# A change to a kernel

A Trainium2 kernel in raw Bass. Each change is traced through the code before it is run; then its result is given, and at the end why.

## The inputs

From the reference program:

~~~python
kernel_name = 'mk_xattn_ffn_d1_seqx_r8_b61e9e'
~~~

The reference program's inputs, by name, type and shape:

~~~text
x: float32 [64, 128, 128]
ctx_1024: float32 [64, 120, 128]
L0_xattn_wq: float32 [128, 128]
L0_xattn_bq: float32 [128]
L0_xattn_wk: float32 [128, 128]
L0_xattn_bk: float32 [128]
L0_xattn_wv: float32 [128, 128]
L0_xattn_bv: float32 [128]
L0_xattn_wo: float32 [128, 128]
L0_xattn_bo: float32 [128]
L0_ffn_gate_w: float32 [8, 128]
L0_ffn_expert_bias: float32 [8]
L0_ffn_w1: float32 [8, 128, 352]
L0_ffn_w2: float32 [8, 352, 128]
L0_ffn_w3: float32 [8, 128, 352]
~~~

## The kernel

This version passes the check below. Parts that the changes do not touch are left out, as marked.

~~~python
from collections import namedtuple
from contextlib import ExitStack
import concourse.bass as bass
from concourse import mybir
F32 = mybir.dt.float32
F32R = mybir.dt.float32r
BF16 = mybir.dt.bfloat16
I32 = mybir.dt.int32
U32 = mybir.dt.uint32
ALU = mybir.AluOpType
ACT = mybir.ActivationFunctionType
AX = mybir.AxisListType
P = 128
HEADS = 16
EPS = 1e-5
def due(n):
    return not isinstance(n, int) or n > 0
def at(step, i, count, first=0):
    if first <= i < count:
        step(i)
def build(nc, x, ctx_in, wqT, bq, wkT, bk, wvT, bv, woT, bo, gateT, ebias, w1, w2, w3, out):
    B, S, D = x.shape
    K = ctx_in.shape[1]
    DH = D // HEADS
    E, _, HID = w1.shape
    T = B * S
    SCALE = float(DH) ** -0.5
    QUADS, PAIRS, HALVES = B // 4, B // 2, 2 * B
    HC = (HID + P - 1) // P
    CHUNK = [min(P, HID - c * P) for c in range(HC)]
    EARLY = QUADS * 3 // 4
    PART = EARLY, QUADS - EARLY
    T_OF = [4 * S * n for n in PART]
    CAP = [n + P for n in T_OF]
    NT_OF = [2 * n // P + E - 1 for n in T_OF]
    NT, NT0 = sum(NT_OF), NT_OF[0]
    assert NT0 <= P
    SPARE = (E - 1) * P
    ROW = D + 1
    NOWHERE = 4 * T
    VW = 32
    B_Q = HEADS
    assert S == P and D == P and HEADS == 16 and DH == 8 and B % 4 == 0
    xs_dram = [nc.dram_tensor(f"expert_rows{i}", [E * n + SPARE, ROW], F32, kind="Internal").ap()
               for i, n in enumerate(CAP)]
    qk_dram = nc.dram_tensor("head_rows", [2, P, 4 * P + 4 * K], F32, kind="Internal").ap()
    nm_dram = nc.dram_tensor("maxima", [2, 2 * B_Q * P], F32, kind="Internal").ap()
    y_dram = [nc.dram_tensor(f"expert_results{i}", [2 * n, D], F32, kind="Internal").ap()
              for i, n in enumerate(T_OF)]
    table_dram = nc.dram_tensor("tile_table", [2, 2, P], I32, kind="Internal").ap()
    with ExitStack() as stack:
        def sb(name, shape, dt=F32):
            return stack.enter_context(nc.sbuf_tensor(name, shape, dt))
        def ps(name, shape, dt=F32):
            return stack.enter_context(nc.psum_tensor(name, shape, dt))
        names = iter(range(10 ** 6))
        def sem(name):
            return stack.enter_context(nc.semaphore(name))
# ... lines 59 to 67 left out
        before = sb("before", [P, P], BF16)
# ... lines 69 to 71 left out
        place_of = sb("place_of", [P, B, 2], I32)
        padding = sb("padding", [P, ROW])
        x_s, c_s = sb("x_s", [P, 3, 2 * D]), sb("c_s", [P, 3, 2 * D])
        x2 = sb("x2", [P, B, D])
# ... lines 76 to 82 left out
        QH, QL, KH, KL = slice(0, 2 * P), slice(2 * P, 4 * P), slice(4 * P, 4 * P + 2 * K), slice(4 * P + 2 * K, 4 * P + 4 * K)
# ... lines 84 to 88 left out
        rden, on, onT = sb("rden", [P, 16, 2]), sb("on", [P, 2, D]), sb("onT", [P, 2 * P])
        xn2, xn2T = sb("xn2", [P, 2, 4, D]), sb("xn2T", [P, 4 * P])
        lmax, ex, esum, rsum = sb("lmax", [P, 4]), sb("ex", [P, 4, E]), sb("esum", [P, 4]), sb("rsum", [P, 4])
        prb, biased = sb("prb", [P, 4, E]), sb("biased", [P, 4, E])
        top, topi = sb("top", [P, 4, 8]), sb("topi", [P, 4, 8], U32)
        chosen = sb("chosen", [P, 2, 5, 2, E], BF16)
        gate_w, gates = sb("gate_w", [P, 4, 2, E]), sb("gates", [P, 2, 4, 2])
        row_of = sb("row_of", [P, 2, 5, E])
        place_w, places = sb("place_w", [P, 4, 2, E]), sb("places", [P, 2, 4, 2], I32)
        rows = sb("rows", [P, 2, 2, ROW])
        second_row = sb("second_row", [P, E])
        region_less = sb("region_less", [P, 2, E])
        upto_e = sb("upto_e", [P, E, E])
        cnt, ntile, jump = sb("cnt", [P, E], I32), sb("ntile", [P, E], I32), sb("jump", [P, E])
        part, upto = sb("part", [P, E, E]), sb("upto", [P, E])
        tvec, passed, skip = sb("tvec", [P, 1]), sb("passed", [P, 1]), sb("skip", [P, 1])
        passes, skips = sb("passes", [P, E]), sb("skips", [P, E])
        tile_col = sb("tile_col", [P, 2, 2], I32)
        ends = sb("ends", [1, 2, E], I32)
        t_exp, t_row = sb("t_exp", [1, 8 + (NT + 3) // 4 * 4], I32), sb("t_row", [1, NT], I32)
        NX = 12
        old_q = qs[:, :, :, :, :, :].rearrange("p r s e b q -> p r (s e b q)").bitcast(F32)
        xs = old_q[:, 2, 0:NX * ROW].rearrange("p (q r) -> p q r", q=NX)
        xsT_h, xsT_l = (qk[:, n, 0:4 * P].rearrange("p (q t) -> p q t", q=4) for n in range(2))
        free = 0
# ... lines 114 to 120 left out
        LG, YB = 4, 4
        both = old_q[:, 0:2, :].rearrange("p r n -> p (r n)").rearrange("p (y g k d) -> p y g k d", y=YB, g=LG, k=2)
        score_b, turned_b = ps("score_b", [P, 2, 512]), ps("turned_b", [P, 2, 512])
        u_b, m_a, m_b, m_c = (ps(n, [P, 512]) for n in ("u_b", "m_a", "m_b", "m_c"))
        h1_b, h3_b = (score_b[:, 0, :], score_b[:, 1, :]), (turned_b[:, 0, :], turned_b[:, 1, :])
        hT_b, y_b = m_a, u_b
        def xT_b(t):
            return score_b[:, 1, t * P:t * P + P] if t < 2 else turned_b[:, 1, 0:P] if t == 2 else m_c[:, 0:P]
        weights, ffn_weights, consts = sem("weights"), sem("ffn_weights"), sem("consts")
        late_weights, cleared_q, cleared_v = sem("late_weights"), sem("cleared_q"), sem("cleared_v")
        ready, bo_p, bo_ready = (sem(n) for n in ("ready", "bo_p", "bo_ready"))
        spare_r, linked = sem("spare_r"), sem("linked")
        weights_h, weights_l = sem("weights_h"), sem("weights_l")
        piece_in = [sem(f"piece_in{n}") for n in range(2)]
        ATTENTION = ("stats1 var1 eps1 mean1 rstd1 shift1 xn xbo T T_e qk qh ql kh kl v v_e S max mT nm_e ST exp PV "
                     "U back rden on onT onT_e O x2 stats2 var2 eps2 mean2 rstd2 shift2 xn2 xn2T xn2T_e logits "
                     "lmax lsub ex esum rsum prb biased top topi chosen gate_w gates pos row_of place_w places "
                     "rows placed").split()
        c = namedtuple("Attention", ATTENTION)(*[sem("a_" + n) for n in ATTENTION])
        x_in, c_in = [sem(f"x_in{n}") for n in range(3)], [sem(f"c_in{n}") for n in range(3)]
        qk_out, nm_out, nm_in = sem("qk_out"), sem("nm_out"), sem("nm_in")
        stacked_q, stacked_k = sem("stacked_q"), sem("stacked_k")
        scat = [sem(f"scat{n}") for n in range(2)]
        table, ended, padded, pad_rows = sem("table"), sem("ended"), sem("padded"), sem("pad_rows")
        counted, table_out = sem("counted"), sem("table_out")
        EXPERTS = "xT xT_h xT_l h act hid hT hT_e y y_e".split()
        f = namedtuple("Experts", EXPERTS)(*[sem("f_" + n) for n in EXPERTS])
        tile_in = [sem(f"tile_in{n}") for n in range(NX)]
        tile_out = [sem(f"tile_out{n}") for n in range(4)]
        y_in = [sem(f"y_in{n}") for n in range(YB)]
        added, total, stored = sem("added"), sem("total"), [sem(f"stored{n}") for n in range(YB)]
        block = stack.enter_context(nc.Block())
        N_WEIGHTS, N_LATE, N_CONSTS, N_READY = 7, 5, 18, 3
        PIECES = 2 * E
        STACK_Q, STACK_K = 16 * 6, 16 * 3
        def piece(n):
            e = n // 2
            cols = slice(e * HID, e * HID + HID)
            return (w1, w1_h[:, cols], w1_l[:, cols], e) if n % 2 == 0 else (w3, w3_h[:, cols], w3_l[:, cols], e)
        def tile(step, t):
            if 0 <= t < NT:
                step(t, t % 4)
        def three_passes(eng, out, lhs, rhs, **where):
            (lh, ll), (rh, rl) = lhs, rhs
            eng.matmul(out, lh, rh, start=True, stop=False, **where)
            eng.matmul(out, lh, rl, start=False, stop=False, **where)
            return eng.matmul(out, ll, rh, start=False, stop=True, **where)
        def settled(eng):
            eng.nop(nofuse=True)
        @block.sync
        def _(eng):
            def load_x(p):
                if due(2 * p - 4): eng.wait_ge(c.xn, 2 * p - 4)
                if due(p - 2): eng.wait_ge(c.xbo, p - 2)
                eng.dma_start(x_s[:, p % 3, :].rearrange("p (b d) -> p b d", b=2),
                              x[2 * p:2 * p + 2, :, :].rearrange("b s d -> s b d")).then_inc(x_in[p % 3], 16)
            def load_c(p):
                if due(p - 2): eng.wait_ge(c.T, p - 2)
                eng.dma_start(c_s[0:K, p % 3, :].rearrange("p (b d) -> p b d", b=2),
                              ctx_in[2 * p:2 * p + 2, :, :].rearrange("b k d -> k b d")).then_inc(c_in[p % 3], 16)
            def write_rows(p):
                eng.wait_ge(c.ql, p + 1)
                eng.wait_ge(c.kl, p + 1)
                if due(p - 1):
                    eng.wait_ge(stacked_q, STACK_Q * (p - 1))
                    eng.wait_ge(stacked_k, STACK_K * (p - 1))
                eng.dma_start(qk_dram[p % 2], qk[:, p % 2, :].bitcast(F32)).then_inc(qk_out, 16)
            def stack_q(p):
                eng.wait_ge(qk_out, 16 * (p + 1))
                if due(4 * p - 8): eng.wait_ge(c.ST, 4 * p - 8)
                eng.wait_ge(cleared_q, min(p + 1, 3))
                parts = qk_dram[p % 2].rearrange("(s x e) c -> e x s c", x=16, e=2)
                for t, cols in enumerate((QH, QL, QH)):
                    for e in range(2):
                        eng.dma_start(qs[4 * e + t:P:8, p % 3, :, e, :, :].rearrange("p s b q -> p s (b q)").bitcast(F32),
                                      parts[e, :, :, cols]).then_inc(stacked_q, 16)
            def stack_k(p):
                eng.wait_ge(qk_out, 16 * (p + 1))
                eng.wait_ge(consts, N_CONSTS)
                if due(4 * p - 8): eng.wait_ge(c.ST, 4 * p - 8)
                parts = qk_dram[p % 2].rearrange("(s x) c -> x s c", x=32)
                for t, cols in enumerate((KH, KH, KL)):
                    eng.dma_start(ks[t:P:4, p % 3, :, :].bitcast(F32), parts[:, :, cols]).then_inc(stacked_k, 16)
            def write_maxima(p):
                eng.wait_ge(c.nm_e, p + 1)
                if due(p - 1): eng.wait_ge(nm_in, 16 * (p - 1))
                eng.dma_start(nm_dram[p % 2].rearrange("(h q) -> h q", q=P), nm_s[:, p % 2, :].bitcast(F32)
                              ).then_inc(nm_out, 16)
            def stack_maxima(p):
                eng.wait_ge(nm_out, 16 * (p + 1))
                if due(4 * p - 8): eng.wait_ge(c.ST, 4 * p - 8)
                eng.dma_start(qs[63:P:64, p % 3, :, :, :, :].rearrange("p s e b q -> p (s e b q)").bitcast(F32),
                              nm_dram[p % 2].rearrange("(a n) -> a n", a=2)).then_inc(nm_in, 16)
            def load_piece(n):
                whole, _, _, e = piece(n)
                if due(n - 1): eng.wait_ge(weights_l, n - 1)
                eng.dma_start(w_in[:, n % 2, :], whole[e, :, :]).then_inc(piece_in[n % 2], 16)
# ... lines 218 to 228 left out
            for dst, src in ((bo_b, bo), (eb_b, ebias)):
                n = src.shape[0]
                eng.dma_start(dst[:, :], src.rearrange("(a n) -> a n", a=1).broadcast_to((P, n))).then_inc(late_weights, 16)
            def later(n):
                if 2 <= n < 2 + HC:
# ... lines 234 to 237 left out
                if 5 <= n < 5 + E - 1:
                    if n == 5:
                        eng.wait_ge(pad_rows, 2)
                    for i in range(2):
                        r = E * CAP[i] + (n - 5) * P
                        eng.dma_start(xs_dram[i][r:r + P, :], padding[:, :]).then_inc(spare_r, 16)
            for n in range(-6, QUADS + 6):
                at(write_rows, 2 * n + 6, PAIRS)
# ... lines 246 to 261 left out
            def pad_ends(i):
                eng.wait_ge(ended, i + 1)
                eng.load(end_rows, ends[0:1, i, :])
                for reg in end_rows:
                    row = bass.RuntimeValue.of_register_unchecked(reg).with_bounds(min_val=0, max_val=E * CAP[i] - P)
                    eng.dma_start(xs_dram[i][bass.ds(row, P), :], padding[:, :]).then_inc(padded, 16)
            def write_table(i):
                n, first = NT_OF[i], NT0 * i
                eng.wait_ge(counted, 2 * (i + 1))
                eng.wait_ge(linked, 1)
                for k in range(2):
                    eng.dma_start(table_dram[i, k].rearrange("(p a) -> p a", a=1), tile_col[:, i, k:k + 1]
                                  ).then_inc(table_out, 16)
                eng.wait_ge(table_out, 32 * (i + 1))
                for k, dst in enumerate((t_row[0:1, first:first + n], t_exp[0:1, 4 + first:4 + first + n])):
                    eng.dma_start(dst, table_dram[i, k:k + 1, 0:n]).then_inc(table, 16)
            def tiles_ready(i):
                for h in range(2):
                    eng.wait_ge(scat[h], 16 * 4 * sum(PART[:i + 1]))
                eng.wait_ge(padded, 16 * E * (i + 1))
                eng.wait_ge(spare_r, 16 * 2 * (E - 1))
                eng.wait_ge(table, 32 * (i + 1))
            def tile_load(t, q):
                i = t >= NT0
                if t == 0: eng.wait_ge(c.ST, HALVES - 8)
                if due(t - NX + 1):
                    eng.wait_ge(f.xT, t - NX + 1)
                    eng.wait_ge(tile_out[q], ((t - NX) // 4 + 1) * 16)
                row = eng.value_load(t_row[0:1, t:t + 1], min_val=0, max_val=E * CAP[i] + SPARE - P)
                eng.dma_start(xs[:, t % NX, :], xs_dram[i][bass.ds(row, P), :]).then_inc(tile_in[t % NX], 16)
            def results_there(i):
                for q in range(4):
                    eng.wait_ge(tile_out[q], 16 * ((sum(NT_OF[:i + 1]) - q + 3) // 4))
            def y_load(n):
                q, i = n % YB, n >= EARLY
                if n < YB: eng.wait_ge(c.ST, HALVES)
                if due(n - YB + 1): eng.wait_ge(total, n - YB + 1)
                first = (n - EARLY * i) * LG
                src = y_dram[i].rearrange("(p b k) d -> p b k d", p=P, k=2)[:, first:first + LG, :, :]
                eng.dma_start(both[:, q, :, :, :], src).then_inc(y_in[q], 16)
            pad_ends(0)
# ... lines 303 to 321 left out
        def _(eng):
            made = [0]
            def const(ins):
                ins.then_inc(consts, 1)
                made[0] += 1
                eng.wait_ge(consts, made[0])
# ... lines 328 to 352 left out
            eng.memset(padding[:, 0:D], 0.0).then_inc(pad_rows, 1)
            eng.memset(padding[:, D:ROW].bitcast(I32), NOWHERE).then_inc(pad_rows, 1)
            def clear_values(p):
                part = v1[:, p * 2 * HEADS * VW:(p + 1) * 2 * HEADS * VW]
                eng.memset(part, 0.0).then_inc(cleared_v, 1)
                eng.wait_ge(cleared_v, 2 * p + 1)
                settled(eng)
                eng.memset(part.rearrange("p (n w) -> p n w", w=VW)[:, :, DH:DH + 1], 1.0).then_inc(cleared_v, 1)
            def rstd(m, var, used, eps, mean, rstd_, shift, mv, ve, mn, rs, sh):
                def run(n):
                    h = n % 2
                    eng.wait_ge(var, m * n + m)
                    if due(m * n - m): eng.wait_ge(used, m * n - m)
                    settled(eng)
                    eng.tensor_scalar(ve[:, h, :], mv[:, h, :, 1], EPS, None, ALU.add).then_inc(eps, 1)
                    eng.tensor_scalar(mn[:, h, :], mv[:, h, :, 0], -1.0, None, ALU.mult).then_inc(mean, 1)
                    eng.wait_ge(eps, n + 1)
                    eng.tensor_tensor(rs[:, h, :], ve[:, h, :], minus_half[:, :].broadcast_to((P, m)),
                                      ALU.pow).then_inc(rstd_, 1)
                    eng.wait_ge(rstd_, n + 1)
                    eng.wait_ge(mean, n + 1)
                    settled(eng)
                    eng.tensor_tensor(sh[:, h, :], mn[:, h, :], rs[:, h, :], ALU.mult).then_inc(shift, 1)
                return run
            def keep_input(p):
                if p == 0:
                    eng.wait_ge(bo_ready, 1)
                eng.wait_ge(x_in[p % 3], 16 * (p // 3 + 1))
                settled(eng)
                eng.tensor_tensor(x2[:, 2 * p:2 * p + 2, :], x_s[:, p % 3, :].rearrange("p (b d) -> p b d", b=2),
                                  bo_sum[:, :].unsqueeze(1).broadcast_to((P, 2, D)), ALU.add).then_inc(c.xbo, 1)
            def gated_rows(b):
                n, u, h = b // 4, b % 4, b % 2
                eng.wait_ge(c.gates, n + 1)
                eng.wait_ge(c.xn2, b + 1)
                if due(b - h): eng.wait_ge(scat[h], 16 * (b - h))
                settled(eng)
                eng.tensor_tensor(rows[:, h, :, 0:D], xn2[:, n % 2, u:u + 1, :].broadcast_to((P, 2, D)),
                                  gates[:, n % 2, u, :].unsqueeze(2).broadcast_to((P, 2, D)), ALU.mult).then_inc(c.rows, 1)
                eng.tensor_copy(rows[:, h, :, D:ROW].bitcast(I32),
                                place_of[:, b:b + 1, :].rearrange("p a k -> p k a")).then_inc(c.placed, 1)
            def send(b, k):
                n, u, h = b // 4, b % 4, b % 2
                if k == 0:
                    eng.wait_ge(c.places, n + 1)
                    eng.wait_ge(c.rows, b + 1)
                    eng.wait_ge(c.placed, b + 1)
                    settled(eng)
                eng.indirect_dma_start(
                    xs_dram[n >= EARLY], bass.IndirectOffsetOnAxis(ap=places[:, n % 2, u, k:k + 1], axis=0),
                    rows[:, h, k, :], None).then_inc(scat[h], 16)
            def scatter(b):
                gated_rows(b)
                send(b, 0)
                send(b, 1)
            rstd1 = rstd(2, c.var1, c.xn, c.eps1, c.mean1, c.rstd1, c.shift1, mv1, ve1, mn1, rs1, sh1)
            rstd2 = rstd(4, c.var2, c.xn2, c.eps2, c.mean2, c.rstd2, c.shift2, mv2, ve2, mn2, rs2, sh2)
            for n in range(-6, QUADS - 2):
                at(keep_input, 2 * n + 9, PAIRS)
                at(keep_input, 2 * n + 10, PAIRS)
                at(rstd1, 2 * n + 10, PAIRS)
                at(clear_values, 2 * n + 10, 4)
                at(scatter, 4 * n - 4, B)
                at(scatter, 4 * n - 3, B)
                at(scatter, 4 * n - 2, B)
                at(scatter, 4 * n - 1, B)
                at(rstd2, n + 1, QUADS)
                at(rstd1, 2 * n + 11, PAIRS)
                at(clear_values, 2 * n + 11, 4)
            def results(t, q):
                i = t >= NT0
                eng.wait_ge(f.y_e, t + 1)
                if t < NX: eng.wait_ge(tile_in[t], 16)
                settled(eng)
                where = xs[:, t % NX, D:ROW].bitcast(I32)
                eng.indirect_dma_start(
                    y_dram[i], bass.IndirectOffsetOnAxis(ap=where, axis=0), y_s[:, q, :], None,
                    bounds_check=2 * T_OF[i] - 1, oob_is_err=False).then_inc(tile_out[q], 16)
            def part_of_sending(n):
                b, part = divmod(n, 3)
                if part == 0:
                    gated_rows(b)
                else:
                    send(b, part - 1)
            for r in range(-2, NT + 2):
                tile(results, r - 2)
                if r == 5:
                    rstd2(QUADS - 1)
                for n, first in ((QUADS - 3, -2), (QUADS - 2, 22), (QUADS - 1, 46)):
                    if r in range(first, first + 24, 2):
                        part_of_sending(12 * n + (r - first) // 2)
        @block.vector
        def _(eng):
            def clear_queries(p):
                eng.memset(qs[:, p, :, :, :, :].bitcast(F32), 0.0).then_inc(cleared_q, 1)
            clear_queries(0)
            eng.wait_ge(weights, 16 * N_WEIGHTS)
            for dst, src in ((wq_p, wq_s), (wk_p, wk_s)):
                eng.tensor_scalar(dst[:, :].rearrange("p (h d e) -> p h e d", e=2, d=DH),
                                  src[:, :].rearrange("p (h e d) -> p h e d", e=2, d=DH),
                                  SCALE if src is wq_s else 1.0, None, ALU.mult).then_inc(ready, 1)
            eng.tensor_scalar(bqs_s[:, :], bq_s[:, :], SCALE, None, ALU.mult).then_inc(ready, 1)
            eng.wait_ge(bo_p, 1)
            eng.tensor_tensor(bo_sum[:, :], bo_b[:, :], m_c[:, 0:D], ALU.add).then_inc(bo_ready, 1)
            def stats1(b):
                p, u = b // 2, b % 2
                eng.wait_ge(x_in[p % 3], 16 * (p // 3 + 1))
                if due(b - 3): eng.wait_ge(c.var1, b - 3)
                settled(eng)
                eng.bn_stats(st1[:, b % 4, :], x_s[:, p % 3, u * D:u * D + D]).then_inc(c.stats1, 1)
            def var1(b):
                p, u = b // 2, b % 2
                eng.wait_ge(c.stats1, b + 1)
                if due(p - 1): eng.wait_ge(c.shift1, p - 1)
                settled(eng)
                eng.bn_aggr(mv1[:, p % 2, u, :], st1[:, b % 4, :]).then_inc(c.var1, 1)
            def low_q(p):
                eng.wait_ge(c.qh, p + 1)
                eng.wait_ge(c.kh, p + 1)
                if due(p - 1): eng.wait_ge(qk_out, 16 * (p - 1))
                eng.scalar_tensor_tensor(out=qk[:, p % 2, QL], in0=m_a[:, 0:2 * P], scalar=bqs_s[:, 0:1],
                                         in1=qk[:, p % 2, QH], op0=ALU.add, op1=ALU.subtract).then_inc(c.ql, 1)
            def low_k(p):
                eng.wait_ge(c.qh, p + 1)
                eng.wait_ge(c.kh, p + 1)
                if due(p - 1): eng.wait_ge(qk_out, 16 * (p - 1))
                eng.scalar_tensor_tensor(out=qk[:, p % 2, KL], in0=m_a[:, 2 * P:2 * P + 2 * K], scalar=bk_s[:, 0:1],
                                         in1=qk[:, p % 2, KH], op0=ALU.add, op1=ALU.subtract).then_inc(c.kl, 1)
            def maxima(g):
                p, u, h = g // 4, g // 2 % 2, g % 2
                eng.wait_ge(c.S, g + 1)
                if due(p - 1): eng.wait_ge(c.mT, p - 1)
                eng.tensor_reduce(nm[:, p % 2, :].rearrange("p (a h n u) -> p a h n u", a=2, h=2, u=2)[:, :, h, :, u],
                                  score_b[:, :, 0:4 * K].rearrange("p a (n k) -> p a n k", k=K),
                                  AX.X, ALU.max, negate=True).then_inc(c.max, 1)
            o_all = m_b[:, :].rearrange("p (t w) -> p t w", w=VW)
            def denominators(m):
                eng.wait_ge(c.back, m + 1)
                if due(m): eng.wait_ge(c.on, m)
                eng.reciprocal(rden[:, :, :], o_all[:, :, DH:2 * DH + 2:DH + 1]).then_inc(c.rden, 1)
            def divide(m):
                eng.wait_ge(c.rden, m + 1)
                if due(m): eng.wait_ge(c.onT, m)
                eng.tensor_tensor(on[:, :, :].rearrange("p b (t j d) -> p (b t) j d", j=2, d=DH),
                                  o_all[:, :, 0:2 * DH + 2].rearrange("p t (j e) -> p t j e", j=2)[:, :, :, 0:DH],
                                  rden[:, :, :].unsqueeze(3).broadcast_to((P, 16, 2, DH)), ALU.mult).then_inc(c.on, 1)
            def residual(m):
                eng.wait_ge(c.O, m + 1)
                eng.wait_ge(c.xbo, m + 1)
                two = x2[:, 2 * m:2 * m + 2, :].rearrange("p b d -> p (b d)")
                eng.tensor_tensor(two, m_c[:, 0:2 * D], two, ALU.add).then_inc(c.x2, 1)
            def stats2(b):
                eng.wait_ge(c.x2, b // 2 + 1)
                if due(b - 3): eng.wait_ge(c.var2, b - 3)
                settled(eng)
                eng.bn_stats(st2[:, b % 4, :], x2[:, b, :]).then_inc(c.stats2, 1)
            def var2(b):
                n, u = b // 4, b % 4
                eng.wait_ge(c.stats2, b + 1)
                if due(n - 1): eng.wait_ge(c.shift2, n - 1)
                settled(eng)
                eng.bn_aggr(mv2[:, n % 2, u, :], st2[:, u, :]).then_inc(c.var2, 1)
            logit = m_b[:, 0:4 * E].rearrange("p (b e) -> p b e", e=E)
            def over_e(a):
                return a.unsqueeze(2).broadcast_to((P, 4, E))
            def logit_max(n):
                eng.wait_ge(c.logits, n + 1)
                if due(n): eng.wait_ge(c.lsub, n)
                eng.tensor_reduce(lmax[:, :], logit, AX.X, ALU.max).then_inc(c.lmax, 1)
            def logit_shift(n):
                eng.wait_ge(c.lmax, n + 1)
                if due(n): eng.wait_ge(c.prb, n)
                eng.tensor_tensor(ex[:, :, :], logit, over_e(lmax[:, :]), ALU.subtract).then_inc(c.lsub, 1)
            def ex_sum(n):
                eng.wait_ge(c.ex, n + 1)
                if due(n): eng.wait_ge(c.rsum, n)
                eng.tensor_reduce(esum[:, :], ex[:, :, :], AX.X, ALU.add).then_inc(c.esum, 1)
            def share(n):
                eng.wait_ge(c.esum, n + 1)
                if due(n): eng.wait_ge(c.prb, n)
                eng.reciprocal(rsum[:, :], esum[:, :]).then_inc(c.rsum, 1)
            def probabilities(n):
                eng.wait_ge(c.rsum, n + 1)
                if due(n): eng.wait_ge(c.gate_w, n)
                eng.tensor_tensor(prb[:, :, :], ex[:, :, :], over_e(rsum[:, :]), ALU.mult).then_inc(c.prb, 1)
            def bias(n):
                eng.wait_ge(c.prb, n + 1)
                if due(n): eng.wait_ge(c.topi, 4 * n)
                eng.tensor_tensor(biased[:, :, :], prb[:, :, :], eb_b[:, :].unsqueeze(1).broadcast_to((P, 4, E)),
                                  ALU.add).then_inc(c.biased, 1)
            def best(b):
                eng.wait_ge(c.biased, b // 4 + 1)
                if due(b - 3): eng.wait_ge(c.topi, b - 3)
                settled(eng)
                eng.max(top[:, b % 4, :], biased[:, b % 4, :]).then_inc(c.top, 1)
            def best_index(b):
                eng.wait_ge(c.top, b + 1)
                if due(b // 4): eng.wait_ge(c.chosen, b // 4)
                settled(eng)
                eng.max_index(topi[:, b % 4, :], top[:, b % 4, :], biased[:, b % 4, :]).then_inc(c.topi, 1)
            def one_hot(n):
                eng.wait_ge(c.topi, 4 * n + 4)
                if due(n - 1): eng.wait_ge(c.pos, n - 1)
                if due(n - 1): eng.wait_ge(c.place_w, n - 1)
                eng.tensor_tensor(
                    chosen[:, n % 2, 0:4, :, :],
                    iota_e[:, :].unsqueeze(1).unsqueeze(1).broadcast_to((P, 4, 2, E)),
                    topi[:, :, 0:2].unsqueeze(3).broadcast_to((P, 4, 2, E)), ALU.is_equal).then_inc(c.chosen, 1)
            def gate_parts(n):
                eng.wait_ge(c.chosen, n + 1)
                if due(n): eng.wait_ge(c.gates, n)
                eng.tensor_tensor(gate_w[:, :, :, :], chosen[:, n % 2, 0:4, :, :],
                                  prb[:, :, :].unsqueeze(2).broadcast_to((P, 4, 2, E)), ALU.mult).then_inc(c.gate_w, 1)
            def gate_sums(n):
                eng.wait_ge(c.gate_w, n + 1)
                if due(4 * n - 4): eng.wait_ge(c.rows, 4 * n - 4)
                eng.tensor_reduce(gates[:, n % 2, :, :], gate_w[:, :, :, :], AX.X, ALU.add).then_inc(c.gates, 1)
            def rank(n):
                h = n % 2
                eng.wait_ge(c.pos, n + 1)
                if due(n): eng.wait_ge(c.row_of, n)
                if due(n - 1): eng.wait_ge(c.place_w, n - 1)
                eng.tensor_tensor(
                    row_of[:, h, :, :], m_b[:, 4 * E:9 * E].rearrange("p (b e) -> p b e", e=E),
                    (second_row[:, :] if n == EARLY else row_of[:, 1 - h, 4, :]).unsqueeze(1).broadcast_to((P, 5, E)),
                    ALU.add).then_inc(c.row_of, 1)
            def place_parts(n):
                h = n % 2
                eng.wait_ge(c.row_of, n + 1)
                if due(n): eng.wait_ge(c.places, n)
                eng.tensor_tensor(place_w[:, :, :, :], chosen[:, h, 0:4, :, :],
                                  row_of[:, h, 0:4, :].unsqueeze(2).broadcast_to((P, 4, 2, E)),
                                  ALU.mult).then_inc(c.place_w, 1)
            def place_sums(n):
                eng.wait_ge(c.place_w, n + 1)
                for h in range(2):
                    if due(n - 1): eng.wait_ge(scat[h], 64 * (n - 1))
                with nc.allow_low_precision(reason="row numbers are whole and below 2**24"):
                    eng.tensor_reduce(places[:, n % 2, :, :], place_w[:, :, :, :], AX.X, ALU.add).then_inc(c.places, 1)
            def low_part(n):
                _, high, low, _ = piece(n)
                eng.wait_ge(weights_h, n + 1)
                eng.tensor_tensor(low, w_in[:, n % 2, :], high, ALU.subtract).then_inc(weights_l, 1)
            made = [0]
            def link(ins):
                ins.then_inc(linked, 1)
                made[0] += 1
                eng.wait_ge(linked, made[0])
            def sums(out, parts):
                link(eng.tensor_reduce(out, parts, AX.X, ALU.add))
            def tile_counts(i):
                last = sum(PART[:i + 1])
                eng.wait_ge(c.row_of, last)
                final = row_of[:, (last - 1) % 2, 4, :]
                eng.tensor_copy(ends[:, i, :], final[0:1, :]).then_inc(ended, 1)
                link(eng.tensor_tensor(cnt[:, :], final, region_less[:, i, :], ALU.subtract))
                link(eng.tensor_scalar(ntile[:, :], cnt[:, :], P.bit_length() - 1, None, ALU.logical_shift_right))
                link(eng.tensor_scalar(jump[:, :], ntile[:, :], -float(P), float(CAP[i]), ALU.mult, ALU.add))
                link(eng.tensor_tensor(part[:, :, :], upto_e[:, :, :],
                                       ntile[:, :].unsqueeze(1).broadcast_to((P, E, E)), ALU.mult))
                sums(upto[:, :], part[:, :, :])
            def tile_rows(i):
                link(eng.tensor_tensor(passes[:, :], tvec[:, :].broadcast_to((P, E)), upto[:, :], ALU.is_ge))
                link(eng.tensor_tensor(skips[:, :], passes[:, :], jump[:, :], ALU.mult))
                sums(skip[:, :], skips[:, :])
                sums(passed[:, :], passes[:, :])
                eng.scalar_tensor_tensor(out=tile_col[:, i, 0:1], in0=tvec[:, :], scalar=float(P),
                                         in1=skip[:, :], op0=ALU.mult, op1=ALU.add).then_inc(counted, 1)
                eng.tensor_scalar(tile_col[:, i, 1:2], passed[:, :], float(E - 1), None, ALU.min).then_inc(counted, 1)
            link(eng.memset(t_exp[:, :], 0))
            for n in range(-6, QUADS - 1):
# ... lines 624 to 683 left out
            def gated(t, q):
                h = q % 2
                eng.wait_ge(f.act, t + 1)
                if due(t - 1): eng.wait_ge(f.hT, t - 1)
                eng.tensor_tensor(hid[:, h, :], h3_b[h][:, 0:HID], act[:, h, :], ALU.mult).then_inc(f.hid, 1)
            def hidden(t, q):
                h = q % 2
                eng.wait_ge(f.hT, t + 1)
                if due(t - 1): eng.wait_ge(f.y, t - 1)
                eng.tensor_copy(hidT[:, h, :, :],
                                hT_b[:, 0:HC * P].rearrange("p (c t) -> p c t", c=HC)).then_inc(f.hT_e, 1)
            def tokens_low(t, q):
                eng.wait_ge(f.xT_h, max(t + 1, 2))
                if t == 0: eng.wait_ge(qk_out, 16 * PAIRS)
                if due(t - 3): eng.wait_ge(f.h, t - 3)
                eng.tensor_tensor(xsT_l[:, q, :], xT_b(t), xsT_h[:, q, :], ALU.subtract).then_inc(f.xT_l, 1)
            def add_up(n):
                q, whole = n % YB, x2[:, n * LG:n * LG + LG, :]
                eng.wait_ge(y_in[q], (n - q) * 4 + 16)
                eng.tensor_tensor(whole, whole, both[:, q, :, 0, :], ALU.add).then_inc(added, 1)
                eng.wait_ge(added, n + 1)
                eng.tensor_tensor(whole, whole, both[:, q, :, 1, :], ALU.add).then_inc(total, 1)
            def place(n):
                rank(n)
                place_parts(n)
                gate_sums(n)
                place_sums(n)
# ... lines 711 to 792 left out
        def _(eng):
            eng.wait_ge(ready, N_READY)
            def normalise1(b):
                p, u = b // 2, b % 2
                eng.wait_ge(c.shift1, p + 1)
                if due(p - 1): eng.wait_ge(c.T, p - 1)
                eng.activation(xn[:, b % 4, :], x_s[:, p % 3, u * D:u * D + D], ACT.Identity,
                               bias=sh1[:, p % 2, u:u + 1], scale=rs1[:, p % 2, u:u + 1]).then_inc(c.xn, 1)
            def inputs(p):
                eng.wait_ge(c.T, p + 1)
                if due(p): eng.wait_ge(c.v, p)
                eng.activation(xcT[:, :], m_a[:, 0:2 * P + 2 * K], ACT.Copy).then_inc(c.T_e, 1)
            def high_q(p):
                eng.wait_ge(c.qk, p + 1)
                if due(p - 1): eng.wait_ge(qk_out, 16 * (p - 1))
                eng.activation(qk[:, p % 2, QH], m_a[:, 0:2 * P], ACT.Identity, bias=bqs_s[:, 0:1]).then_inc(c.qh, 1)
            def high_k(p):
                eng.wait_ge(c.qk, p + 1)
                if due(p - 1): eng.wait_ge(qk_out, 16 * (p - 1))
                eng.activation(qk[:, p % 2, KH], m_a[:, 2 * P:2 * P + 2 * K], ACT.Identity,
                               bias=bk_s[:, 0:1]).then_inc(c.kh, 1)
            def values(p):
                part = 2 * HEADS * VW
                eng.wait_ge(c.v, p + 1)
                eng.wait_ge(cleared_v, min(2 * p + 2, 8))
                if due(4 * p - 12): eng.wait_ge(c.PV, 4 * p - 12)
                eng.activation(
                    v1[0:K, p % 4 * part:p % 4 * part + part].rearrange("k (n w) -> k n w", w=VW)[:, :, 0:DH],
                    m_a[0:K, 0:2 * D].rearrange("k (n d) -> k n d", d=DH), ACT.Copy).then_inc(c.v_e, 1)
            def shifts(p):
                eng.wait_ge(c.mT, p + 1)
                if due(p - 1): eng.wait_ge(nm_out, 16 * (p - 1))
                eng.activation(nm_s[:, p % 2, :], m_c[0:2 * HEADS, 0:P], ACT.Copy).then_inc(c.nm_e, 1)
            def exps(g):
                eng.wait_ge(c.ST, g + 1)
                if due(g - 1): eng.wait_ge(c.PV, g - 1)
                eng.activation(pT[0:K, g % 2 * 1024:g % 2 * 1024 + 1024].rearrange("k (a t) -> k a t", a=2),
                               turned_b[0:K, :, :], ACT.Exp).then_inc(c.exp, 1)
            def context(m):
                eng.wait_ge(c.PV, 4 * m + 4)
                if due(m): eng.wait_ge(c.back, m)
                eng.activation(uT[:, :], u_b[:, :], ACT.Copy).then_inc(c.U, 1)
            def heads(m):
                eng.wait_ge(c.onT, m + 1)
                if due(m): eng.wait_ge(c.O, m)
                eng.activation(onT[:, :], m_c[:, 0:2 * P], ACT.Copy).then_inc(c.onT_e, 1)
            def normalise2(b):
                n, u, h = b // 4, b % 4, b // 4 % 2
                eng.wait_ge(c.shift2, n + 1)
                if due(b - 7): eng.wait_ge(c.rows, b - 7)
                if due(n - 1): eng.wait_ge(c.xn2T, n - 1)
                eng.activation(xn2[:, h, u, :], x2[:, b, :], ACT.Identity, bias=sh2[:, h, u:u + 1],
                               scale=rs2[:, h, u:u + 1]).then_inc(c.xn2, 1)
            def normed(n):
                eng.wait_ge(c.xn2T, n + 1)
                if due(n): eng.wait_ge(c.logits, n)
                eng.activation(xn2T[:, :], m_b[:, :], ACT.Copy).then_inc(c.xn2T_e, 1)
            def router(n):
                eng.wait_ge(c.lsub, n + 1)
                eng.activation(ex[:, :, :], ex[:, :, :], ACT.Exp).then_inc(c.ex, 1)
            def high_part(n):
                _, high, _, _ = piece(n)
                eng.wait_ge(piece_in[n % 2], 16 * (n // 2 + 1))
                eng.activation(high, w_in[:, n % 2, :], ACT.Copy).then_inc(weights_h, 1)
# ... lines 857 to 890 left out
            def tokens_high(t, q):
                eng.wait_ge(f.xT, max(t + 1, 2))
                if t == 0: eng.wait_ge(qk_out, 16 * PAIRS)
                if due(t - 3): eng.wait_ge(f.h, t - 3)
                eng.activation(xsT_h[:, q, :], xT_b(t), ACT.Copy).then_inc(f.xT_h, 1)
            def silu(t, q):
                h = q % 2
                eng.wait_ge(f.h, t + 1)
                if due(t - 1): eng.wait_ge(f.hid, t - 1)
                eng.activation(act[:, h, :], h1_b[h][:, 0:HID], ACT.Silu).then_inc(f.act, 1)
            def result(t, q):
                eng.wait_ge(f.y, t + 1)
                if due(t - q): eng.wait_ge(tile_out[q], (t - q) * 4)
                eng.activation(y_s[:, q, :], y_b[:, 0:D], ACT.Copy).then_inc(f.y_e, 1)
            def store(n):
                eng.wait_ge(total, n + 1)
                dst = out.rearrange("b s d -> s b d")[:, n * LG:n * LG + LG, :]
                eng.dma_start(dst, x2[:, n * LG:n * LG + LG, :]).then_inc(stored[n % YB], 16)
# ... lines 909 to 943 left out
        def _(eng):
            eng.wait_ge(consts, N_CONSTS)
            eng.wait_ge(late_weights, 16 * N_LATE)
            eng.matmul(m_c[:, 0:D], bv_s[:, 0:1].broadcast_to((P, P)), wo_s[:, :],
                       start=True, stop=True).then_inc(bo_p, 1)
            eng.wait_ge(bo_ready, 1)
            def keep_clock_up(n, into=m_c):
                for _ in range(n):
                    eng.matmul(into[:, :], ones[:, :], ones[:, 0:1].broadcast_to((P, 512)), start=True, stop=True)
            def turn_inputs(p):
                eng.wait_ge(c_in[p % 3], 16 * (p // 3 + 1))
                eng.wait_ge(c.xn, 2 * p + 2)
                if due(p): eng.wait_ge(c.v_e, p)
                for u in range(2):
                    eng.transpose(m_a[:, u * P:u * P + P], xn[:, (2 * p + u) % 4, :], ident[:, :])
                for u in range(2):
                    ins = eng.transpose(m_a[:, 2 * P + u * K:2 * P + u * K + K], c_s[0:K, p % 3, u * D:u * D + D],
                                        ident[0:K, 0:K])
                ins.then_inc(c.T, 1)
            def project(p):
                if p == 0:
                    eng.wait_ge(ready, N_READY)
                eng.wait_ge(c.T_e, p + 1)
                eng.matmul(m_a[:, 0:2 * P], wq_p[:, :], xcT[:, 0:2 * P], start=True, stop=True)
                eng.matmul(m_a[:, 2 * P:2 * P + 2 * K], wk_p[:, :], xcT[:, 2 * P:2 * P + 2 * K],
                           start=True, stop=True).then_inc(c.qk, 1)
            def values(p):
                eng.wait_ge(c.ql, p + 1)
                eng.wait_ge(c.kl, p + 1)
                for u in range(2):
                    ins = eng.matmul(m_a[0:K, u * D:u * D + D], xcT[:, 2 * P + u * K:2 * P + u * K + K], wv_s[:, :],
                                     start=True, stop=True)
                ins.then_inc(c.v, 1)
# ... lines 977 to 991 left out
            def turn_maxima(p):
                eng.wait_ge(c.max, 4 * p + 4)
                if p % 2 == 1:
                    if due(p - 2): eng.wait_ge(c.onT_e, p - 2)
                if due(p - 2 - p % 2): eng.wait_ge(c.x2, p - 2 - p % 2)
                eng.transpose(m_c[0:2 * HEADS, 0:P], nm[:, p % 2, :], ident[:, :]).then_inc(c.mT, 1)
# ... lines 998 to 1025 left out
            def turn_back(m):
                eng.wait_ge(c.U, m + 1)
                if due(m): eng.wait_ge(c.on, m)
                if m % 2 == 0:
                    if due(m // 2 - 1): eng.wait_ge(c.lsub, m // 2 - 1)
                else:
                    if due((m - 3) // 2): eng.wait_ge(c.row_of, (m - 3) // 2)
                for a in range(4):
                    ins = eng.transpose(m_b[:, a * P:a * P + P], uT[:, a * P:a * P + P], ident[:, :])
                ins.then_inc(c.back, 1)
            def turn_normed(n):
                eng.wait_ge(c.xn2, 4 * n + 4)
                eng.wait_ge(c.on, min(2 * n + 4, PAIRS))
                if due(n): eng.wait_ge(c.row_of, n)
                for u in range(4):
                    ins = eng.transpose(m_b[:, u * P:u * P + P], xn2[:, n % 2, u, :], ident[:, :])
                ins.then_inc(c.xn2T, 1)
            def logits(n):
                eng.wait_ge(c.xn2T_e, n + 1)
                for u in range(4):
                    ins = eng.matmul(m_b[:, u * E:u * E + E], xn2T[:, u * P:u * P + P], gate_s[:, :],
                                     start=True, stop=True)
                ins.then_inc(c.logits, 1)
# ... lines 1049 to 1060 left out
            def turn_heads(m):
                eng.wait_ge(c.on, m + 1)
                eng.wait_ge(c.nm_e, min(m + 3, PAIRS))
                if due(m): eng.wait_ge(c.x2, m)
                for u in range(2):
                    ins = eng.transpose(m_c[:, u * P:u * P + P], on[:, u, :], ident[:, :])
                ins.then_inc(c.onT, 1)
            def out_proj(m):
                eng.wait_ge(c.onT_e, m + 1)
                eng.wait_ge(c.nm_e, min(m + 4 - m % 2, PAIRS))
                for u in range(2):
                    ins = eng.matmul(m_c[:, u * D:u * D + D], onT[:, u * P:u * P + P], wo_s[:, :],
                                     start=True, stop=True)
                ins.then_inc(c.O, 1)
# ... lines 1075 to 1120 left out
            def expert(t, group):
                return eng.snap(near[t - group + 4], min_val=0, max_val=E - 1)
            def experts(group):
                if group < NT0 <= group + 4:
                    eng.wait_ge(table, 64)
                eng.load(near, t_exp[0:1, group:group + 8])
            def tokens(t, q):
                eng.wait_ge(tile_in[t % NX], 16 * (t // NX + 1))
                if t == 0: eng.wait_ge(c.max, HALVES)
                if t == 2: eng.wait_ge(c.exp, HALVES)
                if t == 3: eng.wait_ge(c.x2, PAIRS)
                if t >= 4: eng.wait_ge(f.xT_l, t)
                eng.transpose(xT_b(t), xs[:, t % NX, 0:D], ident[:, :]).then_inc(f.xT, 1)
            def up(t, q):
                h = q % 2
                eng.wait_ge(f.xT_l, 3 if t == 1 else t + 1)
                if due(t - 1): eng.wait_ge(f.hid, t - 1)
                e = expert(t, t - q)
                tok = xsT_h[:, q, :], xsT_l[:, q, :]
                cols = bass.ds(e * HID, HID)
                three_passes(eng, h1_b[h][:, 0:HID], tok, (w1_h[:, cols], w1_l[:, cols]))
                three_passes(eng, h3_b[h][:, 0:HID], tok, (w3_h[:, cols], w3_l[:, cols])).then_inc(f.h, 1)
            def turn_hidden(t, q):
                h = q % 2
                eng.wait_ge(f.hid, t + 1)
                if due(t): eng.wait_ge(f.hT_e, t)
                for k in range(HC):
                    ins = eng.transpose(hT_b[0:CHUNK[k], k * P:k * P + P],
                                        hid[:, h, k * P:k * P + CHUNK[k]], ident[:, :])
                ins.then_inc(f.hT, 1)
            def down(t, q):
                h = q % 2
                eng.wait_ge(f.hT_e, t + 1)
                if due(t): eng.wait_ge(f.y_e, t)
                e = expert(t, t - t % 4 if q == 0 else t - t % 4 + 4)
                for k in range(HC):
                    ins = eng.matmul(y_b[:, 0:D], hidT[0:CHUNK[k], h, k, :],
                                     w2_s[0:CHUNK[k], k, bass.ds(e * D, D)],
                                     start=(k == 0), stop=(k == HC - 1))
                ins.then_inc(f.y, 1)
            def last_quads(r):
                for n, first in ((QUADS - 2, 3), (QUADS - 1, 23)):
                    if r == first: turn_normed(n)
                    if r == first + 2: logits(n)
                    if r == first + 12: ranks(n)
# ... lines 1166 to 1181 left out
def kernel(**inputs):
# ... lines 1183 to 1195 left out
    for name, value in laid.items():
        a = np.ascontiguousarray(value)
        arrays[f"in_{name}"] = a
        args[name] = nc.dram_tensor(f"in_{name}", a.shape, mybir.dt.from_np(a.dtype), kind="ExternalInput").ap()
    out = nc.dram_tensor("out_0", laid["x"].shape, F32, kind="ExternalOutput").ap()
# ... lines 1201 to 1204 left out
~~~

## The check

Each version is built for the chip and then run in the instruction-level simulator with its race detector on. The run must end, and the outputs must be finite and agree with the reference within bounds. A version can fail by a data race, a semaphore race, a deadlock, NaN or inf, wrong values, a read of memory that it has not written, or a refusal by the build. The simulator fills memory that was never written with NaN and refuses most reads of bytes that still belong to an earlier tile.

## Change 1, to the kernel above

~~~diff
--- before.py
+++ after.py
@@ -95,8 +95,8 @@
         gate_w, gates = sb("gate_w", [P, 4, 2, E]), sb("gates", [P, 2, 4, 2])
         row_of = sb("row_of", [P, 2, 5, E])
         place_w, places = sb("place_w", [P, 4, 2, E]), sb("places", [P, 2, 4, 2], I32)
-        rows = sb("rows", [P, 2, 2, ROW])
-        second_row = sb("second_row", [P, E])
+        rows = sb("rows", [P, 4, 2, ROW])
+        second_row, spacer = sb("second_row", [P, E]), sb("spacer", [P, 32])
         region_less = sb("region_less", [P, 2, E])
         upto_e = sb("upto_e", [P, E, E])
         cnt, ntile, jump = sb("cnt", [P, E], I32), sb("ntile", [P, E], I32), sb("jump", [P, E])
@@ -381,29 +381,37 @@
                 settled(eng)
                 eng.tensor_tensor(x2[:, 2 * p:2 * p + 2, :], x_s[:, p % 3, :].rearrange("p (b d) -> p b d", b=2),
                                   bo_sum[:, :].unsqueeze(1).broadcast_to((P, 2, D)), ALU.add).then_inc(c.xbo, 1)
-            def gated_rows(b):
+            def gated_row(b, k):
                 n, u, h = b // 4, b % 4, b % 2
-                eng.wait_ge(c.gates, n + 1)
-                eng.wait_ge(c.xn2, b + 1)
-                if due(b - h): eng.wait_ge(scat[h], 16 * (b - h))
-                settled(eng)
-                eng.tensor_tensor(rows[:, h, :, 0:D], xn2[:, n % 2, u:u + 1, :].broadcast_to((P, 2, D)),
-                                  gates[:, n % 2, u, :].unsqueeze(2).broadcast_to((P, 2, D)), ALU.mult).then_inc(c.rows, 1)
-                eng.tensor_copy(rows[:, h, :, D:ROW].bitcast(I32),
-                                place_of[:, b:b + 1, :].rearrange("p a k -> p k a")).then_inc(c.placed, 1)
+                if k == 0:
+                    eng.wait_ge(c.gates, n + 1)
+                    eng.wait_ge(c.xn2, b + 1)
+                    if due(b - 3): eng.wait_ge(scat[h], 16 * (b - h - 2))
+                    settled(eng)
+                eng.tensor_tensor(rows[:, u, k, 0:D], xn2[:, n % 2, u, :],
+                                  gates[:, n % 2, u, k:k + 1].broadcast_to((P, D)), ALU.mult).then_inc(c.rows, 1)
+            def placed_row(b, k):
+                eng.tensor_copy(rows[:, b % 4, k, D:ROW].bitcast(I32), place_of[:, b, k:k + 1]).then_inc(c.placed, 1)
             def send(b, k):
                 n, u, h = b // 4, b % 4, b % 2
                 if k == 0:
                     eng.wait_ge(c.places, n + 1)
-                    eng.wait_ge(c.rows, b + 1)
-                    eng.wait_ge(c.placed, b + 1)
-                    settled(eng)
+                eng.wait_ge(c.rows, 2 * b + k + 1)
+                eng.wait_ge(c.placed, 2 * b + k + 1)
+                settled(eng)
                 eng.indirect_dma_start(
                     xs_dram[n >= EARLY], bass.IndirectOffsetOnAxis(ap=places[:, n % 2, u, k:k + 1], axis=0),
-                    rows[:, h, k, :], None).then_inc(scat[h], 16)
+                    rows[:, u, k, :], None).then_inc(scat[h], 16)
             def scatter(b):
-                gated_rows(b)
+                if b % 4 == 0:
+                    gated_row(b, 0)
+                    placed_row(b, 0)
+                gated_row(b, 1)
                 send(b, 0)
+                placed_row(b, 1)
+                if b % 4 < 3:
+                    gated_row(b + 1, 0)
+                    placed_row(b + 1, 0)
                 send(b, 1)
             rstd1 = rstd(2, c.var1, c.xn, c.eps1, c.mean1, c.rstd1, c.shift1, mv1, ve1, mn1, rs1, sh1)
             rstd2 = rstd(4, c.var2, c.xn2, c.eps2, c.mean2, c.rstd2, c.shift2, mv2, ve2, mn2, rs2, sh2)
@@ -428,19 +436,24 @@
                 eng.indirect_dma_start(
                     y_dram[i], bass.IndirectOffsetOnAxis(ap=where, axis=0), y_s[:, q, :], None,
                     bounds_check=2 * T_OF[i] - 1, oob_is_err=False).then_inc(tile_out[q], 16)
-            def part_of_sending(n):
-                b, part = divmod(n, 3)
-                if part == 0:
-                    gated_rows(b)
-                else:
-                    send(b, part - 1)
-            for r in range(-2, NT + 2):
+            def send_alone(b, k):
+                gated_row(b, k)
+                placed_row(b, k)
+                send(b, k)
+            first, sends = 4 * (QUADS - 3), 2 * 4 * 3
+            scatter(first)
+            scatter(first + 1)
+            placed = 4
+            for r in range(2, NT + 2):
                 tile(results, r - 2)
+                if placed < sends:
+                    eng.memset(spacer[:, :], 0.0)
                 if r == 5:
                     rstd2(QUADS - 1)
-                for n, first in ((QUADS - 3, -2), (QUADS - 2, 22), (QUADS - 1, 46)):
-                    if r in range(first, first + 24, 2):
-                        part_of_sending(12 * n + (r - first) // 2)
+                if r % 4 == 0 and placed < sends:
+                    send_alone(first + placed // 2, placed % 2)
+                    eng.memset(spacer[:, :], 0.0)
+                    placed += 1
         @block.vector
         def _(eng):
             def clear_queries(p):
@@ -565,7 +578,7 @@
                                   prb[:, :, :].unsqueeze(2).broadcast_to((P, 4, 2, E)), ALU.mult).then_inc(c.gate_w, 1)
             def gate_sums(n):
                 eng.wait_ge(c.gate_w, n + 1)
-                if due(4 * n - 4): eng.wait_ge(c.rows, 4 * n - 4)
+                if due(4 * n - 4): eng.wait_ge(c.rows, 8 * n - 8)
                 eng.tensor_reduce(gates[:, n % 2, :, :], gate_w[:, :, :, :], AX.X, ALU.add).then_inc(c.gates, 1)
             def rank(n):
                 h = n % 2
@@ -839,7 +852,7 @@
             def normalise2(b):
                 n, u, h = b // 4, b % 4, b // 4 % 2
                 eng.wait_ge(c.shift2, n + 1)
-                if due(b - 7): eng.wait_ge(c.rows, b - 7)
+                if due(b - 7): eng.wait_ge(c.rows, 2 * b - 14)
                 if due(n - 1): eng.wait_ge(c.xn2T, n - 1)
                 eng.activation(xn2[:, h, u, :], x2[:, b, :], ACT.Identity, bias=sh2[:, h, u:u + 1],
                                scale=rs2[:, h, u:u + 1]).then_inc(c.xn2, 1)
~~~

### Trace

1. The hunks in diff order.
 - Buffers: `rows` goes from two slots to four, `[P, 4, 2, ROW]`. `spacer`, `[P, 32]`, is new.
 - `gated_rows(b)` is split into `gated_row(b, k)` and `placed_row(b, k)`, slot `u = b % 4`. `c.rows` and `c.placed` now rise once per (b, k). The reuse wait becomes `scat[h] >= 16 * (b - h - 2)`.
 - `send` waits for `2 * b + k + 1` on both semaphores and reads `rows[:, u, k, :]`. It still increments one of two `scat` semaphores.
 - `scatter(b)` writes ahead the k = 0 row of b + 1 when `b % 4 < 3`.
 - Tail: `part_of_sending` goes. Two `scatter` calls run first, then `send_alone` every fourth r, with memsets of `spacer`.
 - `gate_sums` waits for `8 * n - 8` and `normalise2` for `2 * b - 14` on `c.rows`.

2. Shapes and space. ROW = 129 floats. `rows` grows by 2 * 2 * 129 * 4 = 2064 bytes and `spacer` adds 128 bytes per partition. The total cannot be formed from the printed lines, and the growth is small. `xn2[:, n % 2, u, :]` is [P, D], the gate is [P, 1] broadcast to [P, D], and the output is [P, D]. The placed copy is [P, 1] to [P, 1], both I32. All operands are in SBUF, legal for GpSimd. `spacer` is only written, so no unwritten read arises.

3. Counting in the steady part. For b = 4n the writes are (b,0), (b,1), (b+1,0), (b+1,1), ... up to (b+3,1), since `b % 4 < 3` stops the write-ahead at the quad's end and `b % 4 == 0` supplies the first. Before a quad starts, `c.rows` is 2b. Thus (b,k) brings it to 2b + k + 1, exactly the wait in `send`. `placed_row(b,1)` follows `send(b,0)` but precedes `send(b,1)`; its count is also right.

4. Consumers of `c.rows`. `gate_sums(n)` overwrites `gates[:, n % 2]` last used by quad n-2, whose rows end at 2 * 4 * (n-1) = 8n - 8. Correct. `normalise2(b)` overwrites the slot of b - 8, whose two rows end at 2(b-8) + 2 = 2b - 14. Correct in steady state.

5. Slot reuse, value only. Slot u was last used by b - 4. Each b of parity h adds 32 to `scat[h]`. Through b - 4, the number of such b is (b - 4 - h)/2 + 1, giving 16(b - h - 2). For b = 4 this is 32, for b = 7 it is 64. The guard `due(b - 3)` first fires at b = 4, as it should. The number is arithmetically right.

6. Can other increments meet that number? On the GpSimd queue, `gated_row(4, 0)` comes after `send(0,*)`, `send(1,*)`, `send(2,*)` and `send(3,*)`. `scat[0]` gets 16 each from send(0,0), send(0,1), send(2,0), send(2,1). The wait is for 32, with up to 64 outstanding. Does anything order b = 0's completion before b = 2's increments? For b = 2, `due(-1)` is false, so no wait on `scat` occurs. `send` waits only for `c.places`, `c.rows` and `c.placed`, none of which come from a DMA. All four DMAs can be in flight together.

7. The Trainium skill (DMA: Bandwidth & Descriptors) says that the 16 engines finish independently and that two DMAs in flight sharing a semaphore can fill each other's count; it asks for one semaphore per in-flight slot. Here 32 can be reached with part of the b = 2 increments while a b = 0 descriptor is still reading `rows[:, 0, ...]`. `gated_row(4,0)` then overwrites that slot. The removed wait, `scat[h] >= 16 * (b - h)`, asked for every increment issued so far on that semaphore, so nothing else could meet it. The same mix recurs at later b: at b = 9, h = 1, the wait is 96 while up to 128 has been issued.

8. A second waiter suffers. `place_sums(n)` on Vector waits for `scat[h] >= 64 * (n - 1)` before overwriting `places[:, n % 2]`. Formerly the first b of parity h in quad n-1 waited for the full 64(n-1) before its sends, so nothing beyond could be added early. Now for b = 4(n-1), h = 0, the wait is 64(n-1) - 32. Its sends can add increments while those of 4(n-1) - 2 are unfinished. For n = 2, `scat[0] >= 64` can be met partly by b = 4 with b = 2 incomplete. This wait has become ambiguous too.

9. The tail. `first = 4 * (QUADS - 3)`. `scatter(first)` writes (first,0), (first,1), (first+1,0). `scatter(first + 1)` writes (first+1,1), and, because its b % 4 is 1, also (first+2,0). `placed = 4`, so at r = 4 `send_alone(first + 2, 0)` calls `gated_row(first + 2, 0)` and `placed_row(first + 2, 0)` again. Is the double write harmless? The values are equal, but both counters are now one ahead.

10. Consequence of the extra count. Before `send_alone(first+2, 0)`, `c.rows` is 2(first+2) + 1, already the value its `send` waits for. The rewrite is therefore not covered. For (first+2, 1), the counter enters at 2b + 2, and the wait is 2b + 2, so its newly issued product and copy are not covered either. `settled` is a nop on the sequencer, which is no completion signal. Each later DMA read of `rows` races with its own writes: a data race, certain in structure. It is met only at r = 4 of the tail.

11. Tail progress. Sends 4 to 23 go at r = 4, 8, ..., 80. The last needs results up to t = 78 before it, and tiles from NT0 onwards need all sends through `tiles_ready(1)`. With 16 quads, NT0 is 96 + E - 1, above 78, so no cycle is seen there. `rstd2(QUADS - 1)` at r = 5 keeps its place. The relevant parts of `last_quads`, `mix` and `ranks` are left out, and no verdict rests on them.

12. `spacer` memsets repeat writes to the same bytes on GpSimd with no reader. The cores each serve their own partitions in order, so no cross-core dependence arises.

13. Weighing. Two faults stand. The ambiguous `scat` wait is met first, at b = 4 of the steady loop, and at every b after it in that loop; it is a wait that different DMA increments can satisfy. The duplicated write-ahead at first + 2 gives a data race much later. A detector naming the overwritten slot rather than the wait would report a data race, but the semaphore is the primary fault. Forecast: a semaphore race on `scat`.

Verdict before the run: it fails with a semaphore race (chance of passing: 4 in 100).

### Result

The version failed with a semaphore race.

~~~text
SemaphoreRace: Pool (I-3858) waits for semaphore $186 scat0 >= 32, which can be met by Pool (I-3748) (incremented it to 16), Pool (I-3760) (incremented it to 32) and also by Pool (I-3788) (incremented it to 48), Pool (I-3800) (incremented it to 64): on hardware the wait may pass after either.
~~~

## Trying a fix

Steps 6 to 8: $186 `scat0 >= 32` is b = 4's wait; I-3748 and I-3760 are b = 0's sends, I-3788 and I-3800 b = 2's. Each slot needs its own semaphore, all waiters recounted. Steps 9 and 10: the row already written ahead in the tail must not be rewritten.

~~~diff
--- before.py
+++ after.py
@@ -141,5 +141,5 @@
         qk_out, nm_out, nm_in = sem("qk_out"), sem("nm_out"), sem("nm_in")
         stacked_q, stacked_k = sem("stacked_q"), sem("stacked_k")
-        scat = [sem(f"scat{n}") for n in range(2)]
+        scat = [sem(f"scat{n}") for n in range(4)]
         table, ended, padded, pad_rows = sem("table"), sem("ended"), sem("padded"), sem("pad_rows")
         counted, table_out = sem("counted"), sem("table_out")
@@ -277,6 +277,6 @@
                     eng.dma_start(dst, table_dram[i, k:k + 1, 0:n]).then_inc(table, 16)
             def tiles_ready(i):
-                for h in range(2):
-                    eng.wait_ge(scat[h], 16 * 4 * sum(PART[:i + 1]))
+                for h in range(4):
+                    eng.wait_ge(scat[h], 16 * 2 * sum(PART[:i + 1]))
                 eng.wait_ge(padded, 16 * E * (i + 1))
                 eng.wait_ge(spare_r, 16 * 2 * (E - 1))
@@ -387,5 +387,5 @@
                     eng.wait_ge(c.gates, n + 1)
                     eng.wait_ge(c.xn2, b + 1)
-                    if due(b - 3): eng.wait_ge(scat[h], 16 * (b - h - 2))
+                    if due(b - 3): eng.wait_ge(scat[u], 32 * n)
                     settled(eng)
                 eng.tensor_tensor(rows[:, u, k, 0:D], xn2[:, n % 2, u, :],
@@ -402,5 +402,5 @@
                 eng.indirect_dma_start(
                     xs_dram[n >= EARLY], bass.IndirectOffsetOnAxis(ap=places[:, n % 2, u, k:k + 1], axis=0),
-                    rows[:, u, k, :], None).then_inc(scat[h], 16)
+                    rows[:, u, k, :], None).then_inc(scat[u], 16)
             def scatter(b):
                 if b % 4 == 0:
@@ -438,6 +438,7 @@
                     bounds_check=2 * T_OF[i] - 1, oob_is_err=False).then_inc(tile_out[q], 16)
             def send_alone(b, k):
-                gated_row(b, k)
-                placed_row(b, k)
+                if (b, k) != (first + 2, 0):
+                    gated_row(b, k)
+                    placed_row(b, k)
                 send(b, k)
             first, sends = 4 * (QUADS - 3), 2 * 4 * 3
@@ -599,6 +600,6 @@
             def place_sums(n):
                 eng.wait_ge(c.place_w, n + 1)
-                for h in range(2):
-                    if due(n - 1): eng.wait_ge(scat[h], 64 * (n - 1))
+                for h in range(4):
+                    if due(n - 1): eng.wait_ge(scat[h], 32 * (n - 1))
                 with nc.allow_low_precision(reason="row numbers are whole and below 2**24"):
                     eng.tensor_reduce(places[:, n % 2, :, :], place_w[:, :, :, :], AX.X, ALU.add).then_inc(c.places, 1)
~~~

Slot u gains 32 per quad, and its next sends follow a wait for all 32 * n issued so far, so no other increment can meet any `scat` wait. `c.rows` and `c.placed` match `send` through the tail. Two semaphores more put the last printed one near $231, below 256. The remaining risk is the tail's new schedule against left-out Vector and PE lines, chiefly quad QUADS - 2, now begun at r = 20. Chance of passing: 85 in 100.

The patched version failed with a data race.

~~~text
RaceCondition: Single-core race (core 0)
WRITE(spacer) without proper synchronization with prior op WRITE(spacer) which is Pool instruction #581, but this WRITE is only synchronized with Pool instructions through #576.
Prior Instruction I-5291 :  PL Memset out=[dt.float32@spacer_set:[[32, 128], [1, 32]]] mode=Const constant=0 
Current Instruction I-5298 :  PL Memset out=[dt.float32@spacer_set:[[32, 128], [1, 32]]] mode=Const constant=0 
~~~

### A second try, on top of the first

The `scat` message is gone; a fault that it hid now shows, which step 12 judged harmless. I-5298 and the earlier I-5291, Pool instruction #581, are both `eng.memset(spacer[:, :], 0.0)`, writing all 32 columns. The later one is synchronised with Pool only through #576. Neither memset increments a semaphore, and `results` between two passes waits only for `f.y_e` and `tile_in`, so nothing orders two writes to these bytes; Pool's queue order is no completion signal. Change 1 brought in both calls. Every pair has the slip: the one before `send_alone`, the one after it, and the next r. A repair can let each memset wait for the one before it. One counted semaphore serves both calls and keeps the spacing; separate bytes for each would take far more space.

~~~diff
--- before.py
+++ after.py
@@ -142,4 +142,5 @@
         stacked_q, stacked_k = sem("stacked_q"), sem("stacked_k")
         scat = [sem(f"scat{n}") for n in range(4)]
+        spaced = sem("spaced")
         table, ended, padded, pad_rows = sem("table"), sem("ended"), sem("padded"), sem("pad_rows")
         counted, table_out = sem("counted"), sem("table_out")
@@ -442,4 +443,9 @@
                     placed_row(b, k)
                 send(b, k)
+            spaces = [0]
+            def space():
+                if due(spaces[0]): eng.wait_ge(spaced, spaces[0])
+                eng.memset(spacer[:, :], 0.0).then_inc(spaced, 1)
+                spaces[0] += 1
             first, sends = 4 * (QUADS - 3), 2 * 4 * 3
             scatter(first)
@@ -449,10 +455,10 @@
                 tile(results, r - 2)
                 if placed < sends:
-                    eng.memset(spacer[:, :], 0.0)
+                    space()
                 if r == 5:
                     rstd2(QUADS - 1)
                 if r % 4 == 0 and placed < sends:
                     send_alone(first + placed // 2, placed % 2)
-                    eng.memset(spacer[:, :], 0.0)
+                    space()
                     placed += 1
         @block.vector
~~~

Each memset of `spacer` now follows the completion of the one before, and a wait asks for every increment issued so far, so it cannot be met by another. It waits only for earlier work of its own queue and adds no cycle. The count stays near 100, and one more semaphore fits. What remains is the rest of the tail, where left-out Vector, PE and sync lines could still hide a deadlock or race. Chance of passing: 84 in 100.

The patched version passed the check.

The run confirms both repairs together (not run on a chip); the guard against the rewritten row was not tested alone. The `scat` fault is cured and early refill kept. "Every pair has the slip" is false: from r = 8, `send`'s wait on `c.rows` covers the memset before `send_alone`, and `rstd2`'s waits cover that of r = 5. Waiting there adds order already present.

## Why change 1 failed

The rule is from the Trainium skill (DMA: Bandwidth & Descriptors), as step 7 has it. Before the change, each reuse wait asked for everything issued on its semaphore. On a chip, an early pass could let Pool overwrite `rows` under a scatter and send wrong rows to the experts (not run).

The second fault's rule: the race detector wants two Pool writes to the same bytes ordered by a completion, even on one queue, with equal values and no reader. On `spacer` such an overlap leaves only zeros, so the second patch meets the checker's demand and mends no result.

The trace in hindsight. The forecast was right, and steps 6 and 7 decided it. The second waiter of step 8 follows from the same counts; the patched version waits in `place_sums` for `32 * (n - 1)` on each of four semaphores, which each slot's next send comes after. The double write of steps 9 and 10 recounts correctly; the patched version skips the rewrite in `send_alone`, and no run reported this race. Step 12 was right that the `spacer` memsets have no reader and create no cross-core dependence, but it passed over the unordered writes of one engine, which the checker refused in the first try. Step 11's absence of a cycle is borne out at the size checked: the patched version ran to its end.

To carry over. When a ring of DMA source buffers is deepened and its reuse wait relaxed, check that every increment which a wait does not count is ordered after that wait or after the increments that it counts. Where neither holds, add that order or give each in-flight slot a semaphore of its own. Recount the other waiters on that semaphore too. To pass the race detector, order Pool's repeated writes to a scratch tensor as well, even when nothing reads it.
